# A change to a kernel

A Trainium2 kernel in raw Bass. Each change is traced through the code before it is run; then its result is given, and at the end why.

## The inputs

From the reference program:

~~~python
kernel_name = 'mk_vit_tower_postln_d4_tok_img256_r4_02247c'
~~~

The reference program's inputs, by name, type and shape:

~~~text
x: float32 [64, 64, 64, 4]
L0_tok_W: float32 [128, 4]
L0_tok_b: float32 [128]
L0_attn_E: float32 [64, 256]
L0_attn_Dx: float32 [256, 64]
L0_attn_Dy: float32 [256, 64]
L0_ffn_Wr: float32 [64, 8]
L0_ffn_br: float32 [8]
L0_ffn_ln_g: float32 [8, 64]
L0_ffn_ln_b: float32 [8, 64]
L0_ffn_W1: float32 [8, 64, 256]
L0_ffn_b1: float32 [8, 256]
L0_ffn_W2: float32 [8, 256, 64]
L0_ffn_b2: float32 [8, 64]
L1_attn_Wq: float32 [64, 64]
L1_attn_Wk: float32 [64, 64]
L1_attn_Wv: float32 [64, 64]
L1_attn_Wm: float32 [64, 64]
L1_attn_W1: float32 [128, 128]
L1_attn_W2: float32 [128, 64]
L1_attn_g1: float32 [64]
L1_attn_b1: float32 [64]
L1_attn_g2: float32 [64]
L1_attn_b2: float32 [64]
L1_ffn_route_id: int32 [64]
L1_ffn_Wi: float32 [128, 64]
L1_ffn_bi: float32 [128]
L1_ffn_Wr: float32 [2, 16, 128, 128]
L1_ffn_br: float32 [2, 16, 128]
L1_ffn_Ws: float32 [2, 1, 128, 128]
L1_ffn_bs: float32 [2, 1, 128]
L1_ffn_Wo: float32 [64, 128]
L1_ffn_bo: float32 [64]
L2_attn_c: float32 [1, 64, 64]
L2_ffn_Wg: float32 [64, 8]
L2_ffn_bg: float32 [8]
L2_ffn_bias: float32 [8]
L2_ffn_W1: float32 [8, 64, 128]
L2_ffn_b1: float32 [8, 128]
L2_ffn_W2: float32 [8, 128, 64]
L2_ffn_b2: float32 [8, 64]
L3_attn_a: float32 [64]
L3_attn_W_B: float32 [64, 64]
L3_attn_b_B: float32 [64]
L3_attn_W_C: float32 [64, 64]
L3_attn_b_C: float32 [64]
L3_attn_W_D: float32 [64, 64]
L3_attn_b_D: float32 [64]
L3_ffn_W_gat: float32 [64, 16]
L3_ffn_att_src: float32 [4, 4]
L3_ffn_att_dst: float32 [4, 4]
L3_ffn_b_gat: float32 [16]
L3_ffn_ln_gamma: float32 [16]
L3_ffn_ln_beta: float32 [16]
L3_ffn_W1: float32 [4, 64, 128]
L3_ffn_b1: float32 [4, 128]
L3_ffn_W2: float32 [4, 128, 64]
L3_ffn_b2: float32 [4, 64]
L3_ffn_edge_index: int32 [2, 262144]
~~~

## The kernel

This version passes the check below. Parts that the changes do not touch are left out, as marked.

~~~python
from contextlib import ExitStack
import concourse.bass as bass
from concourse import mybir
from concourse.alu_op_type import AluOpType as ALU
F32 = mybir.dt.float32
I32 = mybir.dt.int32
U32 = mybir.dt.uint32
ACT = mybir.ActivationFunctionType
AX = mybir.AxisListType.X
P = 128
B, T, D = 64, 64, 64
TOK = B * T
HALF = TOK // 2
GC = 512
# ... lines 15 to 20 left out
class Stage:
# ... lines 22 to 27 left out
    def sems(self, names):
        return [self.sem(n) for n in names.split()]
    def sb(self, what, shape, dt=F32):
        return self.ctx.enter_context(self.nc.sbuf_tensor(f"{self.name}_{what}", shape, dt))
# ... lines 32 to 37 left out
class Norm:
    def __init__(self, st, name, con, centred_ps, var_ps, sq, std):
        self.con, self.cp, self.vp, self.sq, self.std = con, centred_ps, var_ps, sq, std
        self.centred, self.squared, self.averaged, self.rooted, self.inverted, self.normed = st.sems(
            " ".join(f"{name}_{x}" for x in "centred squared averaged rooted inverted normed".split()))
# ... lines 43 to 48 left out
    def scalar(self, act, g):
# ... lines 50 to 52 left out
        act.activation(self.std, self.vp, ACT.Sqrt, bias=self.con["eps"]).then_inc(self.rooted, 1)
    def vector(self, v, out, g):
        v.wait_ge(self.rooted, g + 1)
# ... lines 56 to 60 left out
def tokenizer(nc, con, X, a):
    st = Stage(nc, "tok")
# ... lines 63 to 69 left out
    consts_in, w_in, meaned, mean_kept, summed, turned, kept = st.sems(
# ... lines 71 to 111 left out
def first_attention(nc, con, X, a):
    st = Stage(nc, "att0")
# ... lines 114 to 129 left out
    weights_in, grouped, u_made, u_kept, u_summed = st.sems("weights_in grouped u_made u_kept u_summed")
    ran, capped, q_raw, q_first, q_made, s_raw, s_first, sig_made = st.sems("ran capped q_raw q_first q_made s_raw s_first sig_made")
    raw, raw_first, guarded, inverted, kept, scaled, scanned = st.sems("raw raw_first guarded inverted kept scaled scanned")
    grams, masked, v_turned, v_kept, attended, a_kept, y_made, gated, v_made, vs_kept, added = st.sems(
# ... lines 134 to 266 left out
def finish(nc, con, X, out):
    st = Stage(nc, "out")
    rows = [st.sb(f"rows{k}", [P, TJ, P]) for k in range(G)]
    turn_ps = [st.ps(f"turn_ps{k}", [P, GC]) for k in range(G)]
    turned, kept = st.sems("turned kept")
# ... lines 272 to 295 left out
def experts(nc, con, X, a, name, E, HC, act_fn, scored=None, prenorm=False, background=None):
    st = Stage(nc, name)
# ... lines 298 to 327 left out
    weights_in, grouped, scored_ps, biased1, biased2 = st.sems("weights_in grouped scored_ps biased1 biased2")
    best1, is1, cand1, first1, mark1, masked, best2, is2, cand2, first2, mark2, diff, exped = st.sems(
        "best1 is1 cand1 first1 mark1 masked best2 is2 cand2 first2 mark2 diff exped")
    summed, weight1, weight2, half_gate, gate2, gated, turned, turned_kept, bias_out, bias_kept = st.sems(
        "summed weight1 weight2 half_gate gate2 gated turned turned_kept bias_out bias_kept")
    hidden, activated, spread_made, spread_kept, out_made, weighed, accumulated, added, tuned = st.sems(
# ... lines 334 to 489 left out
def second_attention(nc, con, X, a):
    st = Stage(nc, "att1")
# ... lines 492 to 506 left out
    weights_in, ones_set, zero1, zero2, grouped, q_made, kv_made, q_low, q_exp, q_kept = st.sems(
        "weights_in ones_set zero1 zero2 grouped q_made kv_made q_low q_exp q_kept")
    k_low, k_exp, k_kept, v_kept, summed, num_kept, den_kept, num_made, den_made = st.sems(
        "k_low k_exp k_kept v_kept summed num_kept den_kept num_made den_made")
    guarded, inverted, scaled, messaged, merged_made, merged_kept, tuned1, mlp1, relued, mlp2, mlp_kept, tuned2, added, added2 = st.sems(
# ... lines 512 to 644 left out
def routed_mlp(nc, con, X, a):
    st = Stage(nc, "ffn1")
# ... lines 647 to 659 left out
    weights_in, route_in, routed_in, grouped, entered, copied = st.sems("weights_in route_in routed_in grouped entered copied")
    used, residual, biased, layered, left, added = st.sems("used residual biased layered left added")
# ... lines 662 to 744 left out
def third_attention(nc, con, X, a):
    st = Stage(nc, "att2")
# ... lines 747 to 749 left out
    taps_in, stepped, added = st.sems("taps_in stepped added")
# ... lines 751 to 773 left out
def fourth_attention(nc, con, X, a):
    st = Stage(nc, "att3")
# ... lines 776 to 785 left out
    weights_in, chained, u_made, u_kept, stepped, out_made, xg_kept, gelued, sigmoided = st.sems(
        "weights_in chained u_made u_kept stepped out_made xg_kept gelued sigmoided")
    gated, added, added2, conv_done = st.sems("gated added added2 conv_done")
# ... lines 789 to 864 left out
CH = 8
CHUNKS = EW // CH
STEPS = 4
def order_edges(nc, con, X, a):
    st = Stage(nc, "edges")
    src, dst = st.sb("src", [P, EW], I32), st.sb("dst", [P, EW], I32)
    key, inside = st.sb("key", [P, EW]), st.sb("inside", [P, EW])
    top, spare = st.sb("top", [P, CH]), st.sb("spare", [P, CH])
    count, most = st.sb("count", [P, 1]), st.sb("most", [P, 1])
    src_in, dst_in, cleared, capped, keyed, marked, zeroed, counted, maxed, most_kept = st.sems(
        "src_in dst_in cleared capped keyed marked zeroed counted maxed most_kept")
    topped, taken, stored = st.sems("topped taken stored")
    block = st.ctx.enter_context(nc.Block())
    @block.sync
    def _(sp):
        sp.dma_start(src[:, :], a["edge_src"]).then_inc(src_in, 16)
        sp.dma_start(dst[:, :], a["edge_dst"]).then_inc(dst_in, 16)
    @block.gpsimd
    def _(pool):
        pool.wait_ge(counted, 1)
        pool.partition_all_reduce(most[:, :], count[:, :], P, bass.bass_isa.ReduceOp.max).then_inc(maxed, 1)
    @block.vector
    def _(v):
        v.memset(con["keys"], 0.0).then_inc(cleared, 1)
        v.wait_ge(src_in, 16)
        v.tensor_scalar(inside[:, :], src[:, :], float(TOK - 1), 1.0, ALU.min, ALU.add).then_inc(capped, 1)
        v.wait_ge(capped, 1)
        v.wait_ge(dst_in, 16)
        v.scalar_tensor_tensor(key[:, :], dst[:, :], float(TOK), inside[:, :], ALU.mult, ALU.add).then_inc(keyed, 1)
        v.wait_ge(keyed, 1)
        v.tensor_scalar(inside[:, :], dst[:, :], float(TOK), None, ALU.is_lt).then_inc(marked, 1)
        v.wait_ge(marked, 1)
        v.tensor_tensor(key[:, :], key[:, :], inside[:, :], ALU.mult).then_inc(zeroed, 1)
        v.tensor_reduce(count[:, :], inside[:, :], AX, ALU.add).then_inc(counted, 1)
        v.wait_ge(maxed, 1)
        v.tensor_copy(con["most"], most[:, :]).then_inc(most_kept, 1)
        v.wait_ge(zeroed, 1)
        v.wait_ge(cleared, 1)
        v.wait_ge(most_kept, 1)
        n = v.value_load(con["most"][0:1, 0:1], min_val=0, max_val=EW)
        with v.Fori(0, CHUNKS // STEPS) as k:
            with v.If(n > k * (CH * STEPS)):
                for j in range(STEPS):
                    v.max(top[:, :], key[:, :]).then_inc(topped, 1)
                    v.wait_ge(topped, k * STEPS + j + 1)
                    v.tensor_copy(spare[:, :], top[:, :])
                    v.match_replace(key[:, :], top[:, :], key[:, :], 0.0).then_inc(taken, 1)
                    v.tensor_copy(con["keys"][:, bass.ds(k * (CH * STEPS) + j * CH, CH)], top[:, :]).then_inc(stored, 1)
                    v.wait_ge(taken, k * STEPS + j + 1)
                    v.wait_ge(stored, k * STEPS + j + 1)
                    v.memset(spare[:, 0:1], 0.0)
    st.end()
HEADS, GE = 4, 4
GF = HEADS * GE
NF = GF + HEADS
HI = TOK // P
AHEAD = 2
RUN = 16
def graph_attention(nc, con, X, a):
    st = Stage(nc, "gat")
    TILES = HALF // P
    BF16 = mybir.dt.bfloat16
    rows_dram = nc.dram_tensor("gat_rows", (TOK, NF), F32, kind="Internal").ap()
    wg = st.sb("wg", [P, 2 * GF])
    att = st.sb("att", [P, 2, HI, GF])
    norm_par = st.sb("norm_par", [P, 3, HI, GF])
    iota = st.sb("iota", [P, P])
    rowt = st.sb("rowt", [P, HI, NF])
    prod = st.sb("prod", [P, 2, HI, GF])
    ad, shift, selfw = [st.sb(n, [P, HI, HEADS]) for n in ("ad", "shift", "selfw")]
    amax1, amax = st.sb("amax1", [P, HEADS]), st.sb("amax", [P, HEADS])
    rest = st.sb("rest", [P, 2, HI, HEADS])
    adp = st.sb("adp", [P, 3, HI * HEADS], BF16)
    words = [st.sb(f"words{k}", [P, EW + CH * AHEAD], I32) for k in range(2)]
    srci = st.sb("srci", [P, EW + CH * AHEAD], U32)
    low, high = st.sb("low", [P, EW + CH * AHEAD]), st.sb("high", [P, EW + CH * AHEAD])
    index = [st.sb(f"index{k}", [P, CH], U32) for k in range(2)]
    rows = [st.sb(f"rows{k}", [P, CH, NF]) for k in range(2)]
    oh_low = [st.sb(f"oh_low{k}", [P, CH, P]) for k in range(2)]
    oh_high = [st.sb(f"oh_high{k}", [P, CH, HI]) for k in range(2)]
    turned_b = st.sb("turned_b", [P, CH * P], BF16)
    picked = st.sb("picked", [P, CH, HI, HEADS])
# ... lines 947 to 953 stand in the diff
    turn_ps = st.ps("turn_ps", [P, CH * P])
    gat_ps = st.ps("gat_ps", [P, CH, HI * HEADS])
    sum_ps = st.ps("sum_ps", [P, 2, GC])
    HB = HI // 2
    weights_in, chained, featured, tables, maxed, self_ready, self_done, rows_out, zero_set, started = st.sems(
        "weights_in chained featured tables maxed self_ready self_done rows_out zero_set started")
    staged, onehot, turned, turned_kept, target_out, target_read = st.sems(
# ... lines 961 to 967 stand in the diff
    def chunks(eng, body):
        n = eng.value_load(con["most"][0:1, 0:1], min_val=0, max_val=EW)
        with eng.Fori(0, CHUNKS // 2 // RUN) as o:
            with eng.If(n > o * (RUN * 2 * CH)):
                with eng.Fori(0, RUN) as i:
                    with eng.If(n > o * (RUN * 2 * CH) + i * (2 * CH)):
                        for k in range(2):
                            body(o * (RUN * 2) + i * 2 + k, k, o * RUN + i)
        return n
    @block.sync
    def _(sp):
        for dst, src in loads:
            sp.dma_start(dst, a[f"gat_{src}"]).then_inc(weights_in, 16)
        sp.wait_ge(tables, 1)
        sp.dma_start(rows_dram.rearrange("(h p) f -> p h f", p=P), rowt[:, :, :]).then_inc(rows_out, 16)
# ... lines 983 to 993 stand in the diff
        for c in range(AHEAD):
            gather(c + 1, c)
        chunks(pool, lambda c, k, i: gather(c + AHEAD + 1, k))
    @block.tensor
    def _(pe):
        pe.wait_ge(weights_in, 16 * len(loads))
        for n in range(TILES):
            mm = pe.matmul(feat_ps[:, n, :, :].rearrange("p h f -> p (h f)"), X[:, n * P:(n + 1) * P], wg[:, :], start=True, stop=True)
        mm.then_inc(featured, 1)
        pe.wait_ge(zero_set, 1)
        for w in range(2):
            mm = pe.matmul(sum_ps[:, w, :], zeros[:, 0:P], zeros[:, :], start=True, stop=False, skip_group_check=True)
        mm.then_inc(scattered, 1)
        def turn(want, k):
            pe.wait_ge(onehot, want)
            for t in range(CH):
                mm = pe.transpose(turn_ps[:, t * P:(t + 1) * P], oh_low[k][:, t, :], con["ident"])
            mm.then_inc(turned, 1)
        def targets(want, k):
            pe.wait_ge(turned_kept, want)
            for t in range(CH):
                for part in range(3):
                    mm = pe.matmul(gat_ps[:, t, :], turned_b[:, t * P:(t + 1) * P], adp[:, part, :], start=part == 0, stop=part == 2)
            mm.then_inc(target_out, 1)
        pe.wait_ge(prepared, 1)
        turn(1, 0)
        targets(1, 0)
        def chunk(c, k, i):
            turn(c + 2, 1 - k)
            for t in range(CH):
                pe.wait_ge(spreaded, c * CH + t + 1)
                for w in range(2):
                    mm = pe.matmul(sum_ps[:, w, 0:HB * NF], oh_low[k][:, t, :],
                                   spread[:, t, w * HB:(w + 1) * HB, :].rearrange("p h f -> p (h f)"),
                                   start=False, stop=False, skip_group_check=True)
                if t == 1:
                    pe.wait_ge(target_read, c + 1)
                    targets(c + 2, 1 - k)
            mm.then_inc(scattered, 1)
        chunks(pe, chunk)
        for w in range(2):
            mm = pe.matmul(sum_ps[:, w, :], zeros[:, 0:P], zeros[:, :], start=False, stop=True, skip_group_check=True)
        mm.then_inc(all_done, 1)
    @block.scalar
    def _(act):
        act.wait_ge(prepared, 1)
        def stage(c, k):
            act.activation(index[k][:, :], srci[:, bass.ds(c * CH, CH)], ACT.Copy).then_inc(staged, 1)
        for c in range(AHEAD):
            stage(c, c)
        act.wait_ge(self_ready, 1)
        act.activation(selfw[:, :, :], selfw[:, :, :], ACT.Exp).then_inc(self_done, 1)
        def turned_copy(want):
            act.wait_ge(turned, want)
            act.activation(turned_b[:, :], turn_ps[:, :], ACT.Copy).then_inc(turned_kept, 1)
        turned_copy(1)
        def chunk(c, k, i):
            act.wait_ge(target_out, c + 1)
            turned_copy(c + 2)
            act.wait_ge(scored, c + 1)
            act.activation(value[:, :, GF:NF], edge[:, :, :], ACT.Exp).then_inc(weighted, 1)
            act.wait_ge(valued, c + 1)
            stage(c + AHEAD, k)
        chunks(act, chunk)
        act.wait_ge(rooted_in, 1)
        act.activation(std, std,
                       ACT.Sqrt, bias=con["eps"]).then_inc(rooted, 1)
    @block.vector
    def _(v):
        count = 0
        def link(ins):
            nonlocal count
            count += 1
            ins.then_inc(chained, 1)
            v.wait_ge(chained, count)
        f2 = lambda t: t.rearrange("p h f -> p (h f)")
        v.memset(zeros[:, :], 0.0).then_inc(zero_set, 1)
        for w in words:
            link(v.memset(w[:, EW:EW + CH * AHEAD], -1))
        link(v.tensor_scalar(words[0][:, 0:EW], con["keys"], -1.0, None, ALU.add))
# ... lines 1074 to 1163 left out
        v.tensor_scalar(std, std, 1.0 / GF, None, ALU.mult).then_inc(rooted_in, 1)
        v.wait_ge(rooted, 1)
# ... lines 1166 to 1199 left out
def constants(np):
# ... lines 1201 to 1205 left out
    tail = np.zeros((P, 8), np.float32)
# ... lines 1207 to 1212 left out
def kernel(**inputs):
# ... lines 1214 to 1217 left out
    def rows(w):
        z = np.zeros((P, 2) + w.shape[1:], w.dtype)
        z[:D, 0], z[D:, 1] = w, w
        return z
    def cols(w):
        z = np.zeros((w.shape[0], 2, P), w.dtype)
        z[:, 0, :D], z[:, 1, D:] = w, w
        return z
    def both(w):
        n = w.shape[1]
        z = np.zeros((P, 2 * n), w.dtype)
# ... lines 1229 to 1239 left out
    def moe(name, w1, b1, w2, b2, wr=None, biases=()):
# ... lines 1241 to 1245 left out
        z = np.zeros((2, E, P), np.float32)
        z[0, :, :D], z[1, :, D:] = b2, b2
        arrays[f"{name}_b2"] = z.reshape(2 * E, P)
        if wr is not None:
            arrays[f"{name}_wr"] = both(wr)
            biases = list(biases) + [np.zeros(E, np.float32)] * (2 - len(biases))
# ... lines 1252 to 1256 left out
    for E in (4, 8):
        z = np.zeros((2, E, E, P), np.float32)
# ... lines 1259 to 1294 left out
~~~

## The check

Each version is built for the chip and then run in the instruction-level simulator with its race detector on. The run must end, and the outputs must be finite and agree with the reference within bounds. A version can fail by a data race, a semaphore race, a deadlock, NaN or inf, wrong values, a read of memory that it has not written, or a refusal by the build. The simulator fills memory that was never written with NaN and refuses most reads of bytes that still belong to an earlier tile.

## Change 1, to the kernel above

~~~diff
--- before.py
+++ after.py
@@ -947,7 +947,7 @@
     ade, edge, bound = [st.sb(n, [P, CH, HEADS]) for n in ("ade", "edge", "bound")]
     value = st.sb("value", [P, CH, NF])
     spread = st.sb("spread", [P, CH, HI, NF])
-    zeros = st.sb("zeros", [P, GC])
+    zeros, spare = st.sb("zeros", [P, GC]), st.sb("spare", [P, 1])
     std_t = st.sb("std", [P, HI])
     std = std_t[:, :]
     feat_ps = st.ps("feat_ps", [P, TILES, 2, GF])
@@ -961,7 +961,7 @@
         "staged onehot turned turned_kept target_out target_read")
     scored, weighted, valued, spreaded, scattered, prepared, picked1, reduced, step1, step2, step3, step4, all_done = st.sems(
         "scored weighted valued spreaded scattered prepared picked1 reduced step1 step2 step3 step4 all_done")
-    rooted, rooted_in = st.sems("rooted rooted_in")
+    rooted, rooted_in, spare_set = st.sems("rooted rooted_in spare_set")
     gathered = [st.sem(f"gathered{k}") for k in range(2)]
     loads = [(wg[:, :], "wg"), (att[:, :, :, :], "att"), (norm_par[:, :, :, :], "norm"), (iota[:, :], "iota")]
     block = st.ctx.enter_context(nc.Block())
@@ -983,11 +983,14 @@
         sp.wait_ge(rows_out, 16)
     @block.gpsimd
     def _(pool):
+        pool.memset(spare[:, :], 0.0).then_inc(spare_set, 1)
+        pool.wait_ge(spare_set, 1)
         pool.wait_ge(maxed, 1)
         pool.partition_all_reduce(amax[:, :], amax1[:, :], P, bass.bass_isa.ReduceOp.max).then_inc(maxed, 1)
         pool.wait_ge(rows_out, 16)
         def gather(want, k):
             pool.wait_ge(staged, want)
+            pool.tensor_tensor(spare[:, :], spare[:, :], spare[:, :], ALU.add)
             for t in range(CH):
                 pool.indirect_dma_start(rows[k][:, t, :], None, rows_dram,
                                         bass.IndirectOffsetOnAxis(ap=index[k][:, t:t + 1], axis=0)).then_inc(gathered[k], 16)
~~~

### Trace

1. The diff, in order.
- Hunk 1 adds `spare`, an SBUF tensor [P, 1] F32 (tensor name `gat_spare`), beside `zeros`.
- Hunk 2 adds the semaphore `spare_set`.
- Hunk 3 adds, on the gpsimd queue, `pool.memset(spare[:, :], 0.0).then_inc(spare_set, 1)` with `pool.wait_ge(spare_set, 1)`. It also adds, inside `gather`, `pool.tensor_tensor(spare, spare, spare, ALU.add)` with no increment. PSUM banks, DMA shapes and indices stay as they were.

2. Names and space. Stage `edges` also has a `spare`, but `sb` prefixes the stage name, so the tensors are `edges_spare` and `gat_spare`. The Python name `spare` differs from `spread` and is local to `graph_attention`. Growth is 4 bytes of data per partition plus any padding. The full total cannot be formed because stage lines are left out; the growth is small.

3. Operand legality. `tensor_tensor` on GpSimd with F32 SBUF operands is an ordinary form in the Trainium skill's GPSIMD Engine Reference. No operand is in PSUM. All three operands start at partition 0 with shape [128, 1], so nothing is out of bounds.

4. First read of `spare`. Could the first `tensor_tensor` read NaN? The memset writes all 128 partitions and `pool.wait_ge(spare_set, 1)` follows it directly. The wait precedes every `gather`, so the first read sees 0.0. Each later value is 0.0 + 0.0, so no overflow grows over the trips.

5. Semaphore counts. `spare_set` receives one increment from one instruction and has one wait, at 1. The new add increments nothing, so `staged`, `gathered[0]` and `gathered[1]` keep their counts. `maxed` still goes to 1 from elsewhere, then to 2 from `partition_all_reduce`. No wait gains a second way to be met.

6. Could the queue hang? The memset needs nothing, and `pool.wait_ge(maxed, 1)` stands after it. The vector producers need nothing from `spare_set`. In `gather` the add stands after the existing wait and before the DMAs and has no wait of its own. No cycle arises.

7. First two gathers by hand. With AHEAD = 2 the Pool queue holds:
- `gather(1, 0)`: wait staged >= 1, add#1 reads and writes `spare`, eight indirect DMAs on `rows[0]`.
- `gather(2, 1)`: wait staged >= 2, add#2 reads and writes `spare`, eight DMAs on `rows[1]`.

What says that add#1 has completed before add#2 reads? Both `staged` increments come from scalar `stage(0, 0)` and `stage(1, 1)`, issued back to back after `prepared`. Neither waits on Pool, so staged = 2 can hold before add#1 starts. Add#1 carries no `then_inc`, and the Pool queue never waits on `gathered`. Nothing explicit orders the write of add#1 with the read and write of add#2.

8. Do the DMAs between close it? They use `rows`, `index` and `rows_dram`, not `spare`. Their issue on the same queue is not a completion of add#1, and their completions go to `gathered[k]`, which this queue does not consume.

9. Loop trips. Trip c = 0 calls `gather(3, 0)`. The staging of chunk 2 follows `valued` >= 1, which presumably depends on the gathered rows of chunk 0, though the vector lines are left out. That chain concerns gather 1 at best. The adjacent pair gather 2 and gather 3 is not covered by it. Trip c = 1 calls `gather(4, 1)`, and its chain reaches gather 2 while the pair is gather 3 and gather 4. At a middle trip c = 30 the pair is gathers 32 and 33. At the last trip it is again adjacent gathers, two behind at best. The gap repeats everywhere.

10. Does the engine close it? The GPSIMD Engine Reference warns that consecutive Pool instructions are no barrier between cores and describes stale reads where a different core wrote the bytes. Here core k reads only partitions 16k to 16k+15, which it wrote itself, and it finishes its share of one instruction before starting the next. Stale bytes on silicon are therefore unlikely, and the value would be 0.0 anyway. The check, however, judges recorded ordering between accesses. The printed code waits after a same-engine producer elsewhere: `v.wait_ge(keyed, 1)`, `link`, and the added memset wait. The old `edges_spare` accesses also have waits on later completions of their queue between them. The repeated add has no such wait.

11. Weighing. Legality, space, initialisation, counts and output values are sound, as nothing consumes `spare`. The one opening is the in-place read and write of `spare` by successive Pool adds, met first at `gather(2, 1)`. If the detector accepts Pool's per-core order, the version passes; if it requires a completion wait on the same engine, it reports a data race there. The forecast is a data race, with real doubt from step 10.

Verdict before the run: it fails with a data race (chance of passing: 36 in 100).

### Result

The version failed with a data race.

~~~text
RaceCondition: Single-core race (core 0)
READ(gat_spare) without proper synchronization with prior op WRITE(gat_spare) which is Pool instruction #13, but this READ is only synchronized with Pool instructions through #10.
Prior Instruction I-3180 :  PL TensorTensor wait:S[gat_staged]>=1 out=[dt.float32@gat_spare_set:[[1, 128], [1, 1]]] in=[dt.float32@gat_spare_set:[[1, 128], [1, 1]], dt.float32@gat_spare_set:[[1, 128], [1, 1]]] op=AluOpType.add 
Current Instruction I-3206 :  PL TensorTensor wait:S[gat_staged]>=2 out=[dt.float32@gat_spare_set:[[1, 128], [1, 1]]] in=[dt.float32@gat_spare_set:[[1, 128], [1, 1]], dt.float32@gat_spare_set:[[1, 128], [1, 1]]] op=AluOpType.add 
~~~

## Trying a fix

Step 7 found this. I-3180 (`staged` >= 1) is add#1, the write at Pool #13; I-3206 (`staged` >= 2) is add#2, whose read is synchronized only through #10. The repair here counts each add's completion and waits before the next; inside `gather`, that covers every trip.

~~~diff
--- before.py
+++ after.py
@@ -991,5 +991,6 @@
         def gather(want, k):
             pool.wait_ge(staged, want)
-            pool.tensor_tensor(spare[:, :], spare[:, :], spare[:, :], ALU.add)
+            pool.tensor_tensor(spare[:, :], spare[:, :], spare[:, :], ALU.add).then_inc(spare_set, 1)
+            pool.wait_ge(spare_set, want + 1)
             for t in range(CH):
                 pool.indirect_dma_start(rows[k][:, t, :], None, rows_dram,
~~~

The memset leaves `spare_set` at 1, and `want` runs 1, 2, 3 without gaps, so the add of `gather(want, k)` raises it to `want + 1`. Each wait therefore names its own add, and the next add starts after it. The wait needs only an earlier instruction of its queue, so no cycle arises. The remaining risks are one more register expression per looped gather and a fault elsewhere that this one hid. Chance of passing: 93 in 100.

The patched version passed the check.

The run confirms that counting each add on `spare_set` and waiting for `want + 1` satisfies the check and that the looped count holds; the patched version was not run on a chip. The patch cures the fault. It also orders the add before the eight DMAs of its own `gather`, which do not touch `spare`; a wait just before the next add would be enough for the pair reported.

## Why change 1 failed

The rule comes from the message: for this check, issue order on the Pool queue does not count as completion, so a repeated in-place instruction needs a wait on its own completion or on that of a later compute instruction of that queue, or an explicit drain. Before the change `gather` held only the wait on `staged` and the DMAs, so no Pool compute instruction was repeated in it.

On a chip (not run), likely no harm: all operands start at partition 0, so each Q7 core meets only its own bytes, and the Trainium skill's GPSIMD Engine Reference puts the stale read where a different core wrote. Every value is 0.0, and no printed line outside the adds reads `gat_spare`.

The trace in hindsight. The forecast was right, and step 7 decided it. Step 9 leaned on left-out vector lines for the chain through `valued`; the failure is met before any loop trip, so the result does not test it. Step 10 left open whether the checker accepts Pool's per-core order; the result settles that it does not for this pair. The write-write overlap, covered by step 7's "read and write of add#2", is ordered in the patched version by the wait on `spare_set`.

To carry over. When a Pool compute instruction reads or writes bytes that an earlier one of that queue wrote, as an in-place instruction in a repeated body does, check that a wait on the earlier one's completion, or on that of a later compute instruction of that queue (not of a DMA issued there), directly or through another engine, or an explicit drain, stands between them; a wait on another engine's semaphore that does not depend on it gives no such order to this checker.
